# A change to a kernel

A Trainium2 kernel in Tile. Each change is traced through the code before it is run; then its result is given, and at the end why.

## The inputs

From the reference program:

~~~python
kernel_name = 'mk_macaron_d1_jaxref_r8_043eac'
_drawn_inputs = setup_inputs
def setup_inputs(seed: int=0):
    np.random.seed(seed)
    _w = jnp.asarray
    def _L0_attn_setup():
        import jax, jax.numpy as jnp
        import numpy as np
        from jax import lax
        N_EMBD = 128
        N_HEAD = 16
        HEAD_DIM = N_EMBD // N_HEAD
        EPS = 1e-06
        B, T = (4, 256)
        def _feature_map(x):
            return jax.nn.elu(x) + 1.0
        key = jax.random.key(seed)
        ks = jax.random.split(key, 5)
        scale = 1.0 / np.sqrt(N_EMBD)
        return {'x': jax.random.normal(ks[0], (B, T, N_EMBD), jnp.float32), 'W_attn': jax.random.normal(ks[1], (N_EMBD, 3 * N_EMBD), jnp.float32) * scale, 'b_attn': jax.random.normal(ks[2], (3 * N_EMBD,), jnp.float32) * 0.01, 'W_proj': jax.random.normal(ks[3], (N_EMBD, N_EMBD), jnp.float32) * scale, 'b_proj': jax.random.normal(ks[4], (N_EMBD,), jnp.float32) * 0.01}
    _L0_attn_in = _L0_attn_setup()
    def _L0_ffn_setup():
        import jax, jax.numpy as jnp
        import numpy as np
        B, S = (4, 64)
        H = 128
        I = 352
        E = 8
        K = 2
        IS = 176
        key = jax.random.key(seed)
        ks = jax.random.split(key, 8)
        def init(k, shape, fan_in):
            return (jax.random.normal(k, shape, jnp.float32) / np.sqrt(fan_in)).astype(jnp.float32)
        return {'hidden_states': jax.random.normal(ks[0], (B, S, H), jnp.float32), 'gate_w': init(ks[1], (H, E), H), 'Wg': init(ks[2], (E, H, I), H), 'Wu': init(ks[3], (E, H, I), H), 'Wd': init(ks[4], (E, I, H), I), 'Sg': init(ks[5], (H, IS), H), 'Su': init(ks[6], (H, IS), H), 'Sd': init(ks[7], (IS, H), IS)}
    _L0_ffn_in = _L0_ffn_setup()
    _d = {'L0_attn_x': _L0_attn_in['x'], 'L0_attn_W_attn': _L0_attn_in['W_attn'], 'L0_attn_b_attn': _L0_attn_in['b_attn'], 'L0_attn_W_proj': _L0_attn_in['W_proj'], 'L0_attn_b_proj': _L0_attn_in['b_proj'], 'L0_ffn_gate_w': _L0_ffn_in['gate_w'], 'L0_ffn_Wg': _L0_ffn_in['Wg'], 'L0_ffn_Wu': _L0_ffn_in['Wu'], 'L0_ffn_Wd': _L0_ffn_in['Wd'], 'L0_ffn_Sg': _L0_ffn_in['Sg'], 'L0_ffn_Su': _L0_ffn_in['Su'], 'L0_ffn_Sd': _L0_ffn_in['Sd']}
    _x0 = _d['L0_attn_x']
    _d['L0_attn_x'] = jax.random.normal(jax.random.fold_in(jax.random.key(seed), 1), (32, 256, 128), dtype=_x0.dtype)
    del _x0
    return _d
def setup_inputs(seed=0):
    import zlib
    import numpy as np
    out = dict(_drawn_inputs(seed))
    spreads = {}
    factors = {'L0_attn_b_attn': 3.526, 'L0_attn_b_proj': 3.795}
    for name, (base, spread) in spreads.items():
        noise = np.random.default_rng([zlib.crc32(name.encode()), seed]).standard_normal(out[name].shape)
        drawn = base * np.exp(spread * noise) if base else spread * noise
        out[name] = jnp.asarray(drawn.astype(out[name].dtype))
    for name, factor in factors.items():
        out[name] = (out[name] * factor).astype(out[name].dtype)
    return out
~~~

## The kernel

This version passes the check below. Parts that the changes do not touch are left out, as marked.

~~~python
import math
from contextlib import ExitStack
import concourse.bass as bass
import concourse.tile as tile
from concourse import mybir
from concourse._compat import with_exitstack
from concourse.ap import dram_disjoint_views
from concourse.bass import ds
from concourse.masks import make_identity, make_upper_triangular
FP = mybir.dt.float32
FR = mybir.dt.float32r
BF = mybir.dt.bfloat16
I32 = mybir.dt.int32
U32 = mybir.dt.uint32
AF = mybir.ActivationFunctionType
ALU = mybir.AluOpType
AX = mybir.AxisListType
P = 128
LN_EPS = 1e-5
DEN_EPS = 1e-6
N_HEAD = 16
HD = 8
E = 8
NT = 4
GROUPS = ((2, 0), (3, 0), (3, 0), (4, 2), (2, 3), (2, 3), (0, 4), (0, 2), (0, 2))
TAIL = True
XQ = 2
START = 3
WAFTER = 2
WPOOL = 3
PREP = 0
TAGS = {"gu": "gu", "e": "e", "o": "o"}
BANKS = {"gu": 2, "e": 2, "o": 4}
NEWTON = True
CAPS = {"ffn": 2, "attn": 2, "hi": 2, "ex": 1, "sh": 1, "y": 1, "pk": 2}
BUFS = {"x0": 3, "x1": 4, "x2": 3, "xn": 1, "xr": 3, "pk": 2, "kv": 2, "hT": 3, "hi": 2, "hTe": 3}
WIDTH = {"W": 1, "M": 4, "A": 2, "F": 2, "E": 1}
RATE = (1.1, 1.0, 0.9)
XR_ACT = False
@with_exitstack
def kernel_body(
    ctx: ExitStack,
    tc: tile.TileContext,
    x: bass.AP,
    w_attn: bass.AP,
    b_attn: bass.AP,
    w_proj: bass.AP,
    b_proj: bass.AP,
    gate_w: bass.AP,
# ... lines 50 to 56 left out
    groups=GROUPS,
):
    nc = tc.nc
    B, T, C = x.shape
    I = wg.shape[2]
    IS = sg.shape[1]
    NB = B // 2
    assert C == P and T == 2 * P and N_HEAD * HD == C and wg.shape[0] == E
    sizes = [sum(g) for g in groups]
    group_of = {}
    for f in range(2):
        order = [i for i, g in enumerate(groups) for _ in range(g[f])]
        assert len(order) == NB
        group_of.update({(f, n): i for n, i in enumerate(order)})
    assert max(sizes) <= 8
    K3 = 118
    CH = (0, 117, 234)
    KS = (117, 117, 118)
    ISH = IS // 2
    NW = 2 * IS + E
    CR = C + 1
    xv = x.rearrange("b (p s) d -> p b s d", s=2)
    ov = out.rearrange("b (p s) d -> p b s d", s=2)
    const = ctx.enter_context(tc.tile_pool(name="const", bufs=1))
    work = ctx.enter_context(tc.tile_pool(name="work", bufs=2))
    small = ctx.enter_context(tc.tile_pool(name="small", bufs=3))
    ps = ctx.enter_context(tc.tile_pool(name="ps", bufs=8, space=bass.MemoryType.PSUM))
    marks = {"pe": [], "sp": [], "fill": [], "act": []}
    def load_register(engine, key, back, ap, max_val, min_val=0):
        with ExitStack() as s:
            if len(marks[key]) >= back:
                s.enter_context(tc.issue_after(marks[key][-back]))
            return engine.value_load(ap, min_val=min_val, max_val=max_val)
    def psum(name, tag="o"):
        return ps.tile([P, 512], FP, tag=TAGS[tag], name=name, bufs=BANKS[TAGS[tag]])
    xd = [nc.dram_tensor(f"xd{f}", (NB, P, NT, C), FP, kind="Internal").ap() for f in range(2)]
    X = {}
    def load_x(n, stage):
        X[n] = work.tile([P, NT, C], FP, tag=f"x{stage}", name=f"x{stage}_{n}", bufs=BUFS[f"x{stage}"])
        if stage == 0:
            nc.sync.dma_start(
                X[n].rearrange("p (b s) d -> p b s d", s=2), xv[:, 2 * n : 2 * n + 2]
            )
        else:
            nc.sync.dma_start(X[n], xd[stage - 1][n])
    for n in range(BUFS["x0"]):
        load_x(n, 0)
    sh0 = work.tile([P, NW], FP, tag="qkv", name="sh0")
    nc.scalar.dma_start(sh0[:, 0:IS], sg)
    nc.scalar.dma_start(sh0[:, IS : 2 * IS], su)
    nc.scalar.dma_start(sh0[:, 2 * IS : NW], gate_w)
    sd_sb = const.tile([ISH, 2, C], FP, tag="sd", name="sd_sb")
    nc.scalar.dma_start(sd_sb, sd.rearrange("(c p) h -> p c h", c=2))
    ident = const.tile([P, P], FP, tag="ident", name="ident")
    make_identity(nc, ident)
    striu = const.tile([P, P], FP, tag="striu", name="striu")
    make_upper_triangular(nc, striu, val=1.0, diag=False)
    striu_b = const.tile([P, P], BF, tag="striu_b", name="striu_b")
    nc.vector.tensor_copy(striu_b, striu)
    ones_b = const.tile([P, P], BF, tag="ones_b", name="ones_b")
    nc.vector.memset(ones_b, 1.0)
    neg_half = const.tile([P, NT], FP, tag="nhalf", name="neg_half")
    nc.gpsimd.memset(neg_half, -0.5)
    NJX = 2 * NT * max(sizes) + E - 1
    iota_i = const.tile([P, NJX], I32, tag="iota_i", name="iota_i")
    nc.gpsimd.iota(iota_i, pattern=[[1, NJX]], base=0, channel_multiplier=0)
    iota = const.tile([P, NJX], FP, tag="iota", name="iota")
    nc.vector.tensor_copy(iota, iota_i)
    iota128 = const.tile([P, NJX], FP, tag="iota128", name="iota128")
    nc.vector.tensor_scalar_mul(iota128, iota, float(P))
    part_i = const.tile([P, 1], I32, tag="part_i", name="part_i")
    nc.gpsimd.iota(part_i, pattern=[[0, 1]], base=0, channel_multiplier=1)
    part_iota = const.tile([P, 1], FP, tag="part_iota", name="part_iota")
    nc.vector.tensor_copy(part_iota, part_i)
    part_iota128 = const.tile([P, 1], FP, tag="part_iota128", name="part_iota128")
    nc.vector.tensor_scalar_mul(part_iota128, part_iota, float(P))
    tri8 = const.tile([P, E, E], FP, tag="tri8", name="tri8")
    nc.vector.tensor_tensor(
        tri8,
        iota[:, 0:E].unsqueeze(2).to_broadcast([P, E, E]),
        iota[:, 0:E].unsqueeze(1).to_broadcast([P, E, E]),
        ALU.is_ge,
    )
    zero = const.tile([P, CR], FP, tag="zero", name="zero")
    nc.gpsimd.memset(zero, 0.0)
    one_row_f = work.tile([33, P], FP, tag="sv", name="one_row_f", bufs=1)
    nc.vector.memset(one_row_f, 1.0)
    one_row = const.tile([33, P], FR, tag="one_row", name="one_row")
    nc.vector.tensor_copy(one_row, one_row_f)
    capoff = {}
    for g in sorted(set(sizes)):
        caps = (NT * g + 1) * P
        t = const.tile([P, E], BF, tag=f"capoff{g}", name=f"capoff{g}")
        nc.vector.tensor_scalar_mul(t, iota[:, 0:E], float(caps // P))
        capoff[g] = t
    def split(hi, lo, src, engine=None):
        (engine.tensor_copy if engine else nc.scalar.copy)(hi, src)
        (engine or nc.vector).tensor_tensor(lo, src, hi, ALU.subtract)
    sh_hi = const.tile([P, NW], FR, tag="sh_hi", name="sh_hi")
    sh_lo = const.tile([P, NW], FR, tag="sh_lo", name="sh_lo")
    split(sh_hi, sh_lo, sh0)
    W_hi = const.tile([P, E, 2 * I], FR, tag="W_hi", name="W_hi")
    W_lo = const.tile([P, E, 2 * I], FR, tag="W_lo", name="W_lo")
    wd_sb = const.tile([K3, E, 3, C], FP, tag="wd", name="wd_sb")
    wa_hi = const.tile([P, 3 * C], FR, tag="wa_hi", name="wa_hi")
    wa_lo = const.tile([P, 3 * C], FR, tag="wa_lo", name="wa_lo")
    ba = const.tile([33, 3 * C], FR, tag="ba", name="ba")
    bp = const.tile([33, C], FR, tag="bp", name="bp")
    wp_sb = const.tile([P, C], FP, tag="wp", name="wp_sb")
    w0 = []
    for tag, bufs, n in (
        ("prod", 1, 1), ("kv", 2, 1), ("kv", 2, 1), ("pk", 2, 1), ("pk", 2, 1), ("ex", 1, 1), ("qkv", 2, 2)
    ):
        t = work.tile([P, n, 2 * I], FP, tag=tag, name=f"w0_{len(w0)}", bufs=bufs)
        w0 += [t[:, i, :] for i in range(n)]
    def load_weights():
        for e in range(E):
            nc.sync.dma_start(w0[e][:, 0:I], wg[e])
            nc.sync.dma_start(w0[e][:, I : 2 * I], wu[e])
        for c in range(3):
            nc.sync.dma_start(
                wd_sb[0 : KS[c], :, c, :],
                wd[:, CH[c] : CH[c] + KS[c], :].rearrange("e p h -> p e h"),
            )
        nc.sync.dma_start(wp_sb, w_proj)
    def prep_weights():
        load_weights()
        wa = work.tile([P, 3 * C], FP, tag="hi_e", name="w0_attn")
        nc.sync.dma_start(wa, w_attn)
        b0 = work.tile([33, 3 * C], FP, tag="lo_e", name="b0")
        p0 = work.tile([33, C], FP, tag="y_b", name="p0", bufs=1)
        for r in (0, 32):
            nc.sync.dma_start(b0[r : r + 1, :], b_attn.unsqueeze(0))
            nc.sync.dma_start(p0[r : r + 1, :], b_proj.unsqueeze(0))
        for e in range(E):
            if e < WPOOL:
                split(W_hi[:, e, :], W_lo[:, e, :], w0[e], nc.gpsimd)
                continue
            while len(marks["act"]) < WAFTER + e - WPOOL:
                yield 0, 0, 0.5
            with tc.issue_after(marks["act"][-1]):
                split(W_hi[:, e, :], W_lo[:, e, :], w0[e])
            yield 0, 1.0, 0.5
        split(wa_hi, wa_lo, wa)
        yield 0, 1.0, 4.0
        bz = work.tile([33, 3 * C], FP, tag="hi_e", name="bz")
        nc.vector.memset(bz, 0.0)
        nc.vector.tensor_copy(ba, bz)
        nc.vector.tensor_copy(ba[0:1, :], b0[0:1, :])
        bh = work.tile([33, 3 * C], FR, tag="lo_e", name="bh")
        nc.vector.tensor_copy(bh[32:33, :], b0[32:33, :])
        nc.vector.tensor_tensor(ba[32:33, :], b0[32:33, :], bh[32:33, :], ALU.subtract)
        nc.vector.tensor_copy(bp, bz[:, 0:C])
        nc.vector.tensor_copy(bp[0:1, :], p0[0:1, :])
        nc.vector.tensor_copy(bh[32:33, 0:C], p0[32:33, :])
        nc.vector.tensor_tensor(bp[32:33, :], p0[32:33, :], bh[32:33, 0:C], ALU.subtract)
        yield 0, 1.0, 4.0
# ... lines 214 to 216 left out
    def acquire(*keys):
        while any(live[k] >= (CAPS[k] if done or k != "ffn" else BUFS["xr"]) for k in keys):
            yield 0, 0, 0.25
        for k in keys:
            live[k] += 1
    def release(*keys):
        for k in keys:
            live[k] -= 1
    def layernorm(xt, name, xn):
        st = small.tile([P, NT, 6], FP, tag="st", name=f"st_{name}")
        mv = small.tile([P, NT, 2], FP, tag="mv", name=f"mv_{name}")
# ... lines 228 to 230 left out
        ve = small.tile([P, NT], FP, tag="ve", name=f"ve_{name}")
        nc.vector.tensor_scalar_add(ve, mv[:, :, 1], LN_EPS)
        rstd = small.tile([P, NT], FP, tag="rstd", name=f"rstd_{name}")
        if NEWTON:
# ... lines 235 to 237 left out
            t = small.tile([P, NT], FP, tag="nt", name=f"nt_{name}")
# ... lines 239 to 245 left out
        shift = small.tile([P, NT], FP, tag="shift", name=f"shift_{name}")
# ... lines 247 to 256 left out
    def transposed_split(src, name, tag):
        pt = psum(f"pt_{name}")
        for j in range(NT):
            nc.tensor.transpose(pt[:, j * P : (j + 1) * P], src[:, j, :], ident)
        hi = work.tile([P, NT, P], FR, tag=f"hi_{tag}", name=f"hi_{name}", bufs=BUFS["hi"])
        lo = work.tile([P, NT, P], FR, tag=f"lo_{tag}", name=f"lo_{name}", bufs=BUFS["hi"])
        split(hi.rearrange("p j d -> p (j d)"), lo.rearrange("p j d -> p (j d)"), pt)
        return hi, lo
    def matmul3(dst, hi, lo, w_hi, w_lo, start=True):
        nc.tensor.matmul(dst, hi, w_hi, start=start, stop=False)
        nc.tensor.matmul(dst, hi, w_lo, start=False, stop=False)
        nc.tensor.matmul(dst, lo, w_hi, start=False, stop=True)
    class Group:
        def __init__(self, number, n):
            self.n = self.left = n
            self.slot = {}
            self.name = f"{number}"
            nt = NT * self.n
            self.caps = (nt + 1) * P
            self.nj = 2 * nt + E - 1
            rows = E * self.caps + E * P
            self.xs = nc.dram_tensor(f"xs{self.name}", (rows, CR), FP, kind="Internal").ap()
            self.views = dram_disjoint_views(self.xs, 2 * nt + E + 1)
            self.ys = nc.dram_tensor(
                f"ys{self.name}", (self.nj, P, C), FP, kind="Internal"
            ).ap()
            def own(shape, dt, tag):
                return const.tile(shape, dt, tag=tag + self.name, name=tag + self.name)
            self.oh = own([P, nt, 2, E], BF, "oh")
            self.pos = own([P, nt, 2], I32, "pos")
            self.cpos = own([P, nt, 2], I32, "cpos")
            self.eri = own([P, 2], I32, "eri")
            self.runs = own([P, self.n, E], BF, "run")
            nc.sync.dma_start(self.views[2 * nt + E][E * self.caps : rows].rearrange(
                "(k p) d -> p k d", p=P), zero.unsqueeze(1).to_broadcast([P, E, CR]))
    def ffn_head(G, f, n):
        name = f"a{f}_{n}"
        xt = X[n]
        yield from acquire("ffn")
        xr = work.tile([P, 2, NT, CR], FP, tag="xr", name=f"xr_{name}", bufs=BUFS["xr"])
        xn = xr[:, 0, :, 0:C]
        yield from layernorm(xt, name, xn)
        yield from acquire("hi")
        hi, lo = transposed_split(xn, name, "a")
        xr_copy = nc.scalar.copy if XR_ACT else nc.vector.tensor_copy
        xr_copy(xr[:, 1, :, 0:C], xn)
        yield 0.43, 1.0, 1.8
        v8 = small.tile([P, NT, 8], FP, tag="v8", name=f"v8_{name}")
        i8 = small.tile([P, NT, 8], U32, tag="i8", name=f"i8_{name}")
        hT, hh = [], []
        yield from acquire("sh")
        for j in range(NT):
            ph = psum(f"ph_{name}_{j}")
            matmul3(ph[:, 0:NW], hi[:, j, :], lo[:, j, :], sh_hi, sh_lo)
            s = work.tile([P, IS], FP, tag="s_sh", name=f"s_{name}_{j}")
# ... lines 312 to 314 left out
            h = work.tile([P, IS], FP, tag="h_sh", name=f"h_{name}_{j}", bufs=4)
# ... lines 316 to 319 left out
        for i in range(0, NT, 2):
# ... lines 321 to 327 left out
            t = work.tile([ISH, 2, 2, P], FP, tag="hT_sh", name=f"hT_{name}_{i}", bufs=BUFS["hT"])
# ... lines 329 to 333 left out
        idx = small.tile([P, NT, 2], FP, tag="idx", name=f"idx_{name}")
        nc.vector.tensor_copy(idx, i8[:, :, 0:2])
        gap = small.tile([P, NT], FP, tag="gap", name=f"gap_{name}")
        nc.vector.tensor_tensor(gap, v8[:, :, 1], v8[:, :, 0], ALU.subtract)
        th = small.tile([P, NT], FP, tag="th", name=f"th_{name}")
# ... lines 339 to 348 left out
        m = small.tile([P, NT, E], BF, tag="m", name=f"m_{name}")
# ... lines 350 to 358 left out
        before = G.runs[:, slot - 1, :] if not first else None
# ... lines 360 to 374 left out
        with nc.allow_low_precision("counts up to the tiles of a group"):
            if first:
                nc.vector.tensor_reduce(run, m.rearrange("p j e -> p e j"), AX.X, ALU.add)
            else:
                rs = small.tile([P, E], BF, tag="rs", name=f"rs_{name}")
                nc.vector.tensor_reduce(rs, m.rearrange("p j e -> p e j"), AX.X, ALU.add)
                nc.vector.tensor_tensor(run, rs, before, ALU.add)
        rk = small.tile([P, NT, 2, E], FP, tag="rk", name=f"rk_{name}")
        nc.vector.tensor_tensor(rk, prv.unsqueeze(2).to_broadcast([P, NT, 2, E]), oh, ALU.mult)
        rf = small.tile([P, NT, 2], FP, tag="rf", name=f"rf_{name}")
        nc.vector.tensor_reduce(rf, rk, AX.X, ALU.add)
        nc.vector.tensor_copy(G.pos[:, t0 : t0 + NT, :], rf)
        for k, a in enumerate((-0.25, 0.25)):
            nc.vector.tensor_scalar(xr[:, k, :, C], th, a, 0.25, ALU.mult, ALU.add)
        yield 0.1, 0.9, 1.5
        for j in range(NT):
            for k in range(2):
                nc.gpsimd.indirect_dma_start(
                    out=G.views[2 * (t0 + j) + k],
                    out_offset=bass.IndirectOffsetOnAxis(
                        ap=G.pos[:, t0 + j, k : k + 1], axis=0
                    ),
                    in_=xr[:, k, j, :],
                    in_offset=None,
                )
        py = psum(f"py_{name}")
        for j in range(NT):
            for c in range(2):
                nc.tensor.matmul(
                    py[:, j * C : (j + 1) * C],
                    hT[j // 2][:, j % 2, c, :],
                    sd_sb[:, c, :],
                    start=c == 0,
                    stop=c == 1,
                )
        xf = xt.rearrange("p j d -> p (j d)")
        nc.vector.scalar_tensor_tensor(xf, py, 0.5, xf, ALU.mult, ALU.add)
        nc.sync.dma_start(xd[f][n], X.pop(n))
        release("ffn")
        yield 1.7, 0.6, 10.0
        G.left -= 1
        if not G.left:
            yield from group_end(G)
    def group_end(G):
        name = G.name
        nt = NT * G.n
        pc = psum(f"pc_{name}")
        nc.tensor.matmul(pc[:, 0:E], ones_b, G.runs[:, G.n - 1, :], start=True, stop=True)
        cnt = small.tile([P, E], FP, tag="cnt", name=f"cnt_{name}")
        nc.vector.tensor_copy(cnt, pc[:, 0:E])
        zp_f = small.tile([P, E], FP, tag="zp_f", name=f"zp_f{name}")
        nc.vector.scalar_tensor_tensor(
            zp_f, iota[:, 0:E], float(G.caps), cnt, ALU.mult, ALU.add
        )
        zp = small.tile([P, E], I32, tag="zp", name=f"zp_{name}")
        nc.vector.tensor_copy(zp, zp_f)
        for e in range(E):
            r = load_register(
                nc.sync, "fill", 8, zp[0:1, e : e + 1], e * G.caps + nt * P, e * G.caps
            )
            d = nc.sync.dma_start(G.views[2 * nt + e][ds(r, P), :], zero)
            marks["fill"].append(d.ins)
        big = work.tile([P, E, nt], FP, tag="ex", name=f"big1_{name}", bufs=1)
        nc.vector.tensor_tensor(
            big,
            cnt.unsqueeze(2).to_broadcast([P, E, nt]),
            iota128[:, 0:nt].unsqueeze(1).to_broadcast([P, E, nt]),
            ALU.is_gt,
        )
        ne = small.tile([P, E], FP, tag="ne", name=f"ne_{name}")
        nc.vector.tensor_reduce(ne, big, AX.X, ALU.add)
        cm = small.tile([P, E, E], FP, tag="cm", name=f"cm_{name}")
        nc.vector.tensor_tensor(cm, tri8, ne.unsqueeze(1).to_broadcast([P, E, E]), ALU.mult)
        cum = small.tile([P, E], FP, tag="cum", name=f"cum_{name}")
        nc.vector.tensor_reduce(cum, cm, AX.X, ALU.add)
        past = small.tile([P, E], FP, tag="past", name=f"past_{name}")
        nc.vector.tensor_scalar(past, cum, part_iota, None, ALU.is_le)
        er = small.tile([P, 2], FP, tag="er", name=f"er_{name}")
        nc.vector.tensor_reduce(er[:, 0:1], past, AX.X, ALU.add)
        step = small.tile([P, E], FP, tag="step", name=f"step_{name}")
# ... lines 455 to 457 left out
        nc.vector.tensor_tensor(er[:, 1:2], er[:, 1:2], part_iota128, ALU.add)
        nc.vector.tensor_scalar_min(er[:, 0:1], er[:, 0:1], float(E - 1))
        nc.vector.tensor_copy(G.eri, er)
        yield 0.1, 2.0, 2.0
        dl = small.tile([P, E], FP, tag="dl", name=f"dl_{name}")
        nc.vector.tensor_tensor(dl, cum, ne, ALU.subtract)
        nc.vector.tensor_scalar_mul(dl, dl, float(P))
        dl2 = small.tile([P, E], FP, tag="dl2", name=f"dl2_{name}")
        nc.vector.scalar_tensor_tensor(
            dl2, iota[:, 0:E], -float(G.caps), dl, ALU.mult, ALU.add
        )
        q = work.tile([P, nt, 2, E], FP, tag="ex", name=f"q_{name}", bufs=1)
        nc.vector.tensor_tensor(
            q,
            G.oh,
            dl2.unsqueeze(1).unsqueeze(1).to_broadcast([P, nt, 2, E]),
            ALU.mult,
        )
        qr = small.tile([P, nt, 2], FP, tag="qr", name=f"qr_{name}", bufs=1)
        nc.vector.tensor_reduce(qr, q, AX.X, ALU.add)
        pf = small.tile([P, nt, 2], FP, tag="pf", name=f"pf_{name}", bufs=1)
        nc.vector.tensor_copy(pf, G.pos)
# ... lines 480 to 482 left out
    def experts(G):
        name = G.name
        nj = G.nj
        quads = [list(range(q, min(q + 4, nj))) for q in range(0, nj, 4)]
        loaded, prepped = {}, {}
        def load(q):
            xq = work.tile([P, 4, CR], FP, tag="xq", name=f"xq_{name}_{q}", bufs=2)
            for i, j in enumerate(quads[q]):
                r = load_register(
                    nc.sync, "sp", 8, G.eri[j : j + 1, 1:2], E * G.caps + (E - 1) * P
                )
                d = nc.sync.dma_start(xq[:, i, :], G.xs[ds(r, P), :])
                marks["sp"].append(d.ins)
            loaded[q] = xq
        def prep(q):
            js = quads[q]
            xq = loaded.pop(q)
            w = len(js) * P
            pt = psum(f"ptq_{name}_{q}", "o" if TAIL and alone else "e")
            for i in range(len(js)):
                nc.tensor.transpose(pt[:, i * P : (i + 1) * P], xq[:, i, 0:C], ident)
            hi = work.tile([P, 4, P], FR, tag="hi_e", name=f"hiq_{name}_{q}")
            lo = work.tile([P, 4, P], FR, tag="lo_e", name=f"loq_{name}_{q}")
            split(
                hi.rearrange("p j d -> p (j d)")[:, 0:w],
                lo.rearrange("p j d -> p (j d)")[:, 0:w],
                pt[:, 0:w],
            )
            p = small.tile([P, 4], FP, tag="pq", name=f"pq_{name}_{q}")
            nc.vector.tensor_copy(p[:, 0 : len(js)], xq[:, 0 : len(js), C])
            prepped[q] = (hi, lo, p)
        hs, hTs, regs, yqs = {}, {}, {}, {}
        def gate_up(j):
            q, i = divmod(j, 4)
            hi, lo, _ = prepped[q]
            ev = load_register(nc.tensor, "pe", 3, G.eri[j : j + 1, 0:1], E - 1)
            regs[j] = ev
            tag = "o" if TAIL and alone and j % 2 else "gu"
            pg = psum(f"pg_{name}_{j}", tag)
            pu = psum(f"pu_{name}_{j}", tag)
            matmul3(
                pg[:, 0:I], hi[:, i, :], lo[:, i, :],
                W_hi[:, ds(ev, 1), 0:I], W_lo[:, ds(ev, 1), 0:I],
            )
            matmul3(
                pu[:, 0:I], hi[:, i, :], lo[:, i, :],
                W_hi[:, ds(ev, 1), I : 2 * I], W_lo[:, ds(ev, 1), I : 2 * I],
            )
            s = work.tile([P, I], FP, tag="s_e", name=f"s_{name}_{j}")
            nc.scalar.activation(s, pg[:, 0:I], AF.Silu)
            h = work.tile([P, I], FP, tag="h_e", name=f"h_{name}_{j}")
            nc.vector.tensor_tensor(h, s, pu[:, 0:I], ALU.mult)
            hs[j] = h
        def turn(j):
            h = hs.pop(j)
            pth = psum(f"pth_{name}_{j}", "e")
            for c in range(3):
                nc.tensor.transpose(
                    pth[0:K3, c * P : (c + 1) * P], h[:, CH[c] : CH[c] + K3], ident
                )
            hT = work.tile([K3, 3, P], FP, tag="hT_e", name=f"hT_{name}_{j}", bufs=BUFS["hTe"])
            nc.scalar.copy(hT.rearrange("p c d -> p (c d)"), pth[0:K3, 0 : 3 * P])
            hTs[j] = hT, pth
        def down(j):
            q, i = divmod(j, 4)
            js = quads[q]
            if i == 0:
                yqs[q] = work.tile([P, 4, C], FP, tag="yq", name=f"yq_{name}_{q}")
            p = prepped[q][2]
            hT, pth = hTs.pop(j)
            py = pth[:, 3 * P : 4 * P]
            ev = regs.pop(j)
            for c in range(3):
                mm = nc.tensor.matmul(
                    py,
                    hT[0 : KS[c], c, :],
                    wd_sb[0 : KS[c], ds(ev, 1), c, :],
                    start=c == 0,
                    stop=c == 2,
                )
            marks["pe"].append(mm.ins)
            yq = yqs[q]
            nc.scalar.activation(
                yq[:, i, :], py, AF.Copy, scale=p[:, i : i + 1]
            )
            if j == js[-1]:
                nc.sync.dma_start(
                    G.ys[js[0] : js[0] + len(js)].rearrange("j p d -> p j d"),
                    yq[:, 0 : len(js), :],
                )
        for q in range(XQ):
# ... lines 574 to 589 left out
    def combine(G, f, n, last):
        t0 = NT * G.slot[f, n]
        ysf = G.ys.rearrange("j p d -> (j p) d")
        xt = X[n]
        for k in range(2):
            for j in range(NT):
                nc.gpsimd.indirect_dma_start(
                    out=xt[:, j, :],
                    out_offset=None,
                    in_=ysf,
                    in_offset=bass.IndirectOffsetOnAxis(
                        ap=G.cpos[:, t0 + j, k : k + 1], axis=0
                    ),
                    compute_op=ALU.add,
                )
        yield 0, 0, 13.0
        if last:
            nc.sync.dma_start(
                ov[:, 2 * n : 2 * n + 2], xt.rearrange("p (b s) d -> p b s d", s=2)
            )
            yield 0, 0, 1.0
    def attention(n):
        name = f"b{n}"
        xt = X[n]
        yield from acquire("attn")
        xn = work.tile([P, NT, C], FP, tag="xn", name=f"xn_{name}", bufs=BUFS["xn"])
        yield from layernorm(xt, name, xn)
        yield from acquire("hi", "ex")
        hi, lo = transposed_split(xn, name, "a")
        yield 0.43, 0.6, 1.8
        qkv = work.tile([P, NT, 3 * C], FP, tag="qkv", name=f"qkv_{name}")
        ex = work.tile([P, NT, 2 * C], FP, tag="ex", name=f"ex_{name}", bufs=1)
        for j in range(NT):
            pq = psum(f"pq_{name}_{j}")
            nc.tensor.matmul(pq[:, 0 : 3 * C], one_row, ba, start=True, stop=False)
            matmul3(pq[:, 0 : 3 * C], hi[:, j, :], lo[:, j, :], wa_hi, wa_lo, start=False)
            nc.scalar.copy(qkv[:, j, :], pq[:, 0 : 3 * C])
            nc.scalar.activation(ex[:, j, :], pq[:, 0 : 2 * C], AF.Relu, scale=-1.0)
            yield 0.65, 0, 0.5 if j < NT - 1 else 1.5
        release("hi")
        nc.scalar.activation(ex, ex, AF.Exp, scale=-1.0)
        qk = qkv[:, :, 0 : 2 * C]
        nc.vector.scalar_tensor_tensor(qk, qk, 0.0, ex, ALU.max, ALU.add)
        release("ex")
        yield 0, 1.2, 4.0
        yield from acquire("y", "pk")
        HH = N_HEAD
        y = work.tile([P, NT, HH, HD], FP, tag="y_b", name=f"y_{name}", bufs=1)
        def heads(t, j, part):
            return t[:, j, part * C : (part + 1) * C].rearrange("p (h i) -> p h i", i=HD)
        def own_scores(b):
            je, jo = 2 * b, 2 * b + 1
            qq = work.tile([P, 3, HH, HD], FP, tag="qq", name=f"qq_{name}_{b}")
            for i, (a, c) in enumerate(((je, je), (jo, je), (jo, jo))):
                nc.gpsimd.tensor_tensor(qq[:, i], heads(qk, a, 0), heads(qk, c, 1), ALU.mult)
            return qq
        def sums(b):
            je, jo = 2 * b, 2 * b + 1
            kv = work.tile([P, 8 * C], FP, tag="kv", name=f"kv_{name}_{b}", bufs=BUFS["kv"])
            pk = work.tile([P, 9 * C], FP, tag="pk", name=f"pk_{name}_{b}", bufs=BUFS["pk"])
# ... lines 650 to 664 left out
        for b in range(2):
            je, jo = 2 * b, 2 * b + 1
            pk = pks[b]
            nd = work.tile([P, 2, HH, HD + 1], FP, tag="nd", name=f"nd_{name}_{b}")
            for part in range(3):
                pS = psum(f"pS_{name}_{b}_{part}")
                w = 512 if part < 2 else C
                nc.tensor.matmul(
                    pS[:, 0:w], striu, pk[:, part * 512 : part * 512 + w], start=True, stop=True
                )
                prod = work.tile([P, 2, w], FP, tag="prod", name=f"prod_{name}_{b}_{part}", bufs=1)
                hs = slice(part * HH // 2, (part + 1) * HH // 2) if part < 2 else slice(0, HH)
                for s, j in enumerate((je, jo)):
                    q = heads(qk, j, 0)
                    if part < 2:
                        nc.vector.tensor_tensor(
                            prod[:, s].rearrange("p (h j i) -> p h j i", j=HD, i=HD),
                            pS.rearrange("p (h j i) -> p h j i", j=HD, i=HD),
                            q[:, hs, :].unsqueeze(2).to_broadcast([P, HH // 2, HD, HD]),
                            ALU.mult,
                        )
# ... lines 686 to 713 left out
            sv = work.tile([P, 3, HH, HD + 1], FP, tag="sv", name=f"sv_{name}_{b}", bufs=1)
# ... lines 715 to 724 left out
            rden = small.tile([P, 2, HH], FP, tag="rden", name=f"rden_{name}_{b}")
            nc.vector.tensor_scalar_add(rden, nd[:, :, :, HD], DEN_EPS)
            nc.vector.reciprocal(rden, rden)
            nc.vector.tensor_tensor(
                y[:, je : jo + 1],
                nd[:, :, :, 0:HD],
                rden.unsqueeze(3).to_broadcast([P, 2, HH, HD]),
                ALU.mult,
            )
            release("pk")
            yield 0, 1.8, 1.0
        pyt = psum(f"pyt_{name}")
        for j in range(NT):
            nc.tensor.transpose(
                pyt[:, j * P : (j + 1) * P], y[:, j].rearrange("p h i -> p (h i)"), ident
            )
        yT = work.tile([P, NT, P], FP, tag="y_b", name=f"yT_{name}", bufs=1)
        nc.scalar.copy(yT.rearrange("p j d -> p (j d)"), pyt)
        yield 0.43, 0, 1.0
        po = psum(f"po_{name}")
        nc.tensor.matmul(
            po.rearrange("p (j d) -> p j d", j=NT),
            one_row,
            bp.unsqueeze(1).to_broadcast([33, NT, C]),
            start=True,
            stop=False,
        )
# ... lines 752 to 759 left out
    Gs = {}
    def group(f, n):
        i = group_of[f, n]
        if i not in Gs:
            Gs[i] = Group(i, sizes[i])
        return Gs[i]
    def head_block(n):
        G = group(0, n)
        if n >= BUFS["x0"]:
            load_x(n, 0)
        yield 0, 0, 3.0
        yield from ffn_head(G, 0, n)
    def middle_block(n):
        G = group(1, n)
        load_x(n, 1)
        yield from combine(group(0, n), 0, n, False)
        yield from attention(n)
        yield from ffn_head(G, 1, n)
    def final_block(n):
        load_x(n, 2)
        yield from combine(group(1, n), 1, n, True)
    lanes = {
        "W": [("W", 0, lambda n: prep_weights())],
        "M": [("M", n, middle_block) for n in range(NB)],
        "A": [("A", n, head_block) for n in range(NB)],
        "F": [("F", n, final_block) for n in range(NB)],
        "E": [("E", i, lambda i: experts(Gs[i])) for i in range(len(groups))],
    }
    active = []
    now = dve = 0.0
    def ready_at(kind, n):
        if kind in "MF":
            return done.get(("E", group_of["MF".index(kind), n]), math.inf)
        if kind == "E":
            return done.get(("route", n), math.inf)
        return 0.0
# ... lines 796 to 831 left out
_INS = [
# ... lines 833 to 845 left out
_OUTS = [((32, 256, 128), "float32")]
def kernel(**inputs):
# ... lines 848 to 854 left out
    for name in _INS:
        a = _np.ascontiguousarray(inputs[name])
        arrays[f"in_{name}_dram"] = a
        args.append(
            nc.dram_tensor(
# ... lines 860 to 862 left out
    for i, (shape, dtype) in enumerate(_OUTS):
        dt = _mybir.dt.from_np(_np.dtype(dtype))
        args.append(nc.dram_tensor(f"out_{i}_dram", shape, dt, kind="ExternalOutput").ap())
# ... lines 866 to 871 left out
~~~

## The check

Each version is built for the chip and then run in the instruction-level simulator with its race detector on. The run must end, and the outputs must be finite and agree with the reference within bounds. A version can fail by a data race, a semaphore race, a deadlock, NaN or inf, wrong values, a read of memory that it has not written, or a refusal by the build. The simulator fills memory that was never written with NaN and refuses most reads of bytes that still belong to an earlier tile. Tile gives a tile its slot at its first write; tiles of one tag take their slots in the order in which the code first writes them, while other ready work may be reordered; a deadlock over slots is found when the kernel is built.

## Change 1, to the kernel above

~~~diff
--- before.py
+++ after.py
@@ -74,7 +74,11 @@
     KS = (117, 117, 118)
     ISH = IS // 2
     NW = 2 * IS + E
-    CR = C + 1
+    CR = C + 2
+    assert groups[-1][0] == 0
+    LAST = len(groups) - 1
+    TAILN = groups[-1][1]
+    TROWS = TAILN * NT * P
     xv = x.rearrange("b (p s) d -> p b s d", s=2)
     ov = out.rearrange("b (p s) d -> p b s d", s=2)
     const = ctx.enter_context(tc.tile_pool(name="const", bufs=1))
@@ -130,6 +134,8 @@
     nc.vector.tensor_copy(part_iota, part_i)
     part_iota128 = const.tile([P, 1], FP, tag="part_iota128", name="part_iota128")
     nc.vector.tensor_scalar_mul(part_iota128, part_iota, float(P))
+    part_iota4 = const.tile([P, 1], FP, tag="part_iota4", name="part_iota4")
+    nc.vector.tensor_scalar_mul(part_iota4, part_iota, float(NT))
     tri8 = const.tile([P, E, E], FP, tag="tri8", name="tri8")
     nc.vector.tensor_tensor(
         tri8,
@@ -143,6 +149,14 @@
     nc.vector.memset(one_row_f, 1.0)
     one_row = const.tile([33, P], FR, tag="one_row", name="one_row")
     nc.vector.tensor_copy(one_row, one_row_f)
+    nc.vector.tensor_scalar_add(zero[:, C + 1 : CR], part_iota, float(TROWS))
+    place = const.tile([P, NT], FP, tag="place", name="place")
+    nc.vector.tensor_scalar(
+        place, iota[:, 0:NT], part_iota4, None, ALU.add
+    )
+    acc = [
+        nc.dram_tensor(f"acc{i}", (TROWS + P, C), FP, kind="Internal").ap() for i in range(2)
+    ]
     capoff = {}
     for g in sorted(set(sizes)):
         caps = (NT * g + 1) * P
@@ -268,6 +282,7 @@
         nc.tensor.matmul(dst, lo, w_hi, start=False, stop=True)
     class Group:
         def __init__(self, number, n):
+            self.number = number
             self.n = self.left = n
             self.slot = {}
             self.name = f"{number}"
@@ -287,8 +302,18 @@
             self.cpos = own([P, nt, 2], I32, "cpos")
             self.eri = own([P, 2], I32, "eri")
             self.runs = own([P, self.n, E], BF, "run")
+            if number == LAST:
+                nc.sync.dma_start(
+                    acc[1][0:TROWS].rearrange("(k p) d -> p k d", p=P),
+                    zero[:, 0:C].unsqueeze(1).to_broadcast([P, TAILN * NT, C]),
+                )
+                for a in acc:
+                    nc.sync.dma_start(a[TROWS : TROWS + P], zero[:, 0:C])
             nc.sync.dma_start(self.views[2 * nt + E][E * self.caps : rows].rearrange(
                 "(k p) d -> p k d", p=P), zero.unsqueeze(1).to_broadcast([P, E, CR]))
+    def block_of(a, n):
+        b = n - (NB - TAILN)
+        return a[b * NT * P : (b + 1) * NT * P].rearrange("(p j) d -> p j d", j=NT)
     def ffn_head(G, f, n):
         name = f"a{f}_{n}"
         xt = X[n]
@@ -384,6 +409,13 @@
         rf = small.tile([P, NT, 2], FP, tag="rf", name=f"rf_{name}")
         nc.vector.tensor_reduce(rf, rk, AX.X, ALU.add)
         nc.vector.tensor_copy(G.pos[:, t0 : t0 + NT, :], rf)
+        if G.number == LAST:
+            b = n - (NB - TAILN)
+            nc.vector.tensor_scalar_add(
+                xr[:, :, :, C + 1],
+                place.unsqueeze(1).to_broadcast([P, 2, NT]),
+                float(b * NT * P),
+            )
         for k, a in enumerate((-0.25, 0.25)):
             nc.vector.tensor_scalar(xr[:, k, :, C], th, a, 0.25, ALU.mult, ALU.add)
         yield 0.1, 0.9, 1.5
@@ -409,7 +441,10 @@
                 )
         xf = xt.rearrange("p j d -> p (j d)")
         nc.vector.scalar_tensor_tensor(xf, py, 0.5, xf, ALU.mult, ALU.add)
-        nc.sync.dma_start(xd[f][n], X.pop(n))
+        if G.number < LAST:
+            nc.sync.dma_start(xd[f][n], X.pop(n))
+        else:
+            nc.sync.dma_start(block_of(acc[0], n), X.pop(n))
         release("ffn")
         yield 1.7, 0.6, 10.0
         G.left -= 1
@@ -510,11 +545,15 @@
             )
             p = small.tile([P, 4], FP, tag="pq", name=f"pq_{name}_{q}")
             nc.vector.tensor_copy(p[:, 0 : len(js)], xq[:, 0 : len(js), C])
-            prepped[q] = (hi, lo, p)
+            at = None
+            if G.number == LAST:
+                at = small.tile([P, 4], I32, tag="at", name=f"at_{name}_{q}")
+                nc.vector.tensor_copy(at[:, 0 : len(js)], xq[:, 0 : len(js), C + 1])
+            prepped[q] = (hi, lo, p, at)
         hs, hTs, regs, yqs = {}, {}, {}, {}
         def gate_up(j):
             q, i = divmod(j, 4)
-            hi, lo, _ = prepped[q]
+            hi, lo = prepped[q][0:2]
             ev = load_register(nc.tensor, "pe", 3, G.eri[j : j + 1, 0:1], E - 1)
             regs[j] = ev
             tag = "o" if TAIL and alone and j % 2 else "gu"
@@ -548,7 +587,7 @@
             js = quads[q]
             if i == 0:
                 yqs[q] = work.tile([P, 4, C], FP, tag="yq", name=f"yq_{name}_{q}")
-            p = prepped[q][2]
+            p, at = prepped[q][2:]
             hT, pth = hTs.pop(j)
             py = pth[:, 3 * P : 4 * P]
             ev = regs.pop(j)
@@ -565,7 +604,15 @@
             nc.scalar.activation(
                 yq[:, i, :], py, AF.Copy, scale=p[:, i : i + 1]
             )
-            if j == js[-1]:
+            if G.number == LAST:
+                nc.gpsimd.indirect_dma_start(
+                    out=acc[j % 2],
+                    out_offset=bass.IndirectOffsetOnAxis(ap=at[:, i : i + 1], axis=0),
+                    in_=yq[:, i, :],
+                    in_offset=None,
+                    compute_op=ALU.add,
+                )
+            elif j == js[-1]:
                 nc.sync.dma_start(
                     G.ys[js[0] : js[0] + len(js)].rearrange("j p d -> p j d"),
                     yq[:, 0 : len(js), :],
@@ -776,8 +823,18 @@
         yield from attention(n)
         yield from ffn_head(G, 1, n)
     def final_block(n):
-        load_x(n, 2)
-        yield from combine(group(1, n), 1, n, True)
+        if group_of[1, n] < LAST:
+            load_x(n, 2)
+            yield from combine(group(1, n), 1, n, True)
+            return
+        t = [work.tile([P, NT, C], FP, tag="x2", name=f"t{i}_{n}", bufs=BUFS["x2"]) for i in range(2)]
+        for i in range(2):
+            nc.sync.dma_start(t[i], block_of(acc[i], n))
+        nc.vector.tensor_tensor(t[0], t[0], t[1], ALU.add)
+        nc.sync.dma_start(
+            ov[:, 2 * n : 2 * n + 2], t[0].rearrange("p (b s) d -> p b s d", s=2)
+        )
+        yield 0, 0.6, 3.0
     lanes = {
         "W": [("W", 0, lambda n: prep_weights())],
         "M": [("M", n, middle_block) for n in range(NB)],
~~~

### Trace

1. Hunks, in order.
- a. `CR = C + 2` = 130; `LAST` = 8, `TAILN` = 2, `TROWS` = 2·4·128 = 1024. Widens `zero`, `xr`, `xq`, `xs`.
- b. New const `part_iota4` [128,1].
- c. Vector write to `zero[:, 129:130]`; const `place` [128,4]; DRAM `acc0`, `acc1` of (1152,128).
- d. `self.number`.
- e. For group 8, sync DMAs from `zero[:, 0:C]` into `acc[1][0:1024]` and rows 1024:1152 of both.
- f. `block_of`.
- g. `ffn_head`: writes `xr[:, :, :, C + 1]` under `if G.number == LAST`.
- h. Group 8 stores `X` to `acc[0]` in place of `xd`.
- i. `prep`: tile `at` (I32, tag "at", pool `small`, 3 slots).
- j. `gate_up` and `down` unpack the longer tuple.
- k. `down`: group 8 scatter-adds `yq[:, i, :]` into `acc[j % 2]`.
- l. `final_block`: two "x2" tiles, an add, a store to `ov`.

2. Constants. NB = 32 // 2 = 16. `groups[-1]` = (0, 2), so the assert holds. The second entries give 0+0+0+2+3+3+4+2+2 = 16, so f = 1 blocks 14 and 15 belong to group 8, and b = n − 14 is 0 or 1. Group 8 has nt = 8, caps = 1152, nj = 23.

3. Who writes each column of `xr`, shape [128, 2, 4, 130]? The tile is new at every `ffn_head` call, tag "xr", 3 slots.
- Columns 0:128, k = 0: `layernorm` into `xn = xr[:, 0, :, 0:C]`.
- Columns 0:128, k = 1: `xr_copy(xr[:, 1, :, 0:C], xn)`.
- Column 128: `tensor_scalar(xr[:, k, :, C], th, a, 0.25, ...)`, both k.
- Column 129: only the new `tensor_scalar_add`, inside `if G.number == LAST`.
The reader is unconditional: `in_=xr[:, k, j, :]`, all 130 columns, for j in 0..3, k in 0..1.

4. Trips by hand. First head block: f = 0, n = 0, `group_of[0, 0]` = 0, so `G.number` = 0 ≠ 8 and the guard skips the write. The first scatter (j = 0, k = 0) reads bytes 0..519 of each partition of `xr_a0_0`; bytes 516..519 have no printed writer under that name. They hold either the NaN fill or what another tile left at that address. n = 1 and n = 2 (groups 0 and 1) behave alike. Middle trip, n = 3: the slot is reused from an earlier `xr` tile, and column 129 is again unwritten under the new name, so those bytes are not this tile's. Last trips, f = 1, n = 14 and 15: the write runs, with offsets 0 and 512, and the read is covered. Of 32 `ffn_head` calls, 30 read an unwritten column.

5. Can left-out lines cover it? Parts of `ffn_head` and `layernorm` are left out and are not guessed at. The diff does not touch them, in the passing version `xr` ended at column 128, and `layernorm` receives only the 0:C view. On the printed lines the gap is open on every schedule, starting at the first head block.

6. Where do those bytes go if the read is let through? The scatter is a plain copy into `xs0`; `load` brings `G.xs[ds(r, P), :]` into `xq`, 130 wide. `prep` uses `xq[:, i, 0:C]` and `xq[..., C]`; column 129 is read by an engine only under `G.number == LAST`. No output of groups 0..7 depends on it, so the fault is the read at the scatter itself, with NaN at most carried through DMAs.

7. `zero`. `gpsimd.memset(zero, 0.0)` covers 130 columns, then Vector overwrites column 129 with 1024 + p; both are accesses to one tile, which Tile tracks. `part_iota` is written earlier by `tensor_copy(part_iota, part_i)`. Columns 0:129 stay 0, so padding rows still carry input 0 and weight 0. `place` = j + 4p uses an fp32 [128,1] pointer scalar, legal on Vector.

8. Index against layout. `block_of` uses `"(p j) d -> p j d"` with j = 4, so row = 512b + 4p + j, equal to `place` + `b * NT * P`. Maximum 512 + 508 + 3 = 1023, exact in fp32; the copy to I32 loses nothing.

9. Are scatter indices unique within one DMA? The Trainium skill, "DMA: Bandwidth & Descriptors", states that a repeated destination index in one indirect scatter keeps a single writer's contribution. One tile j holds one expert's rows; a token picks two different experts, so it appears once. Padding: the fill writes `zero` partition p to row r + p with r = e·1152 + cnt; a tile holds only a consecutive run of fewer than 128 of these, indices 1024 upward, distinct. Empty tiles from the region past `E * self.caps` give 1024..1151. All lie below 1152 rows; the row offsets `er[:, 1:2]` are partly left out.

10. Accumulates beside each other. The same page warns that an accumulating DMA loses writes landing beside it unless the earlier DMA's semaphore is awaited. Tiles j = 0, 2, …, 22 hit `acc[0]`, j = 1, …, 21 hit `acc[1]`. Each names the whole tensor as `out`, not a `dram_disjoint_views` view, so each overlaps the one before on the same tensor, its zero fills and, for `acc[0]`, the store of step 1h; Tile generates the semaphores from that access history. A race here is possible only if that tracking misses DRAM writes, and it would come at the end of the run.

11. Initial contents. `acc[0]` rows 0:512 and 512:1024 come from the stores for n = 14, 15, which precede `group_end(G)` in trace order; rows 1024:1152 from the loop `for a in acc`. `acc[1]` is zeroed over 0:1024 and 1024:1152. Every accumulated byte has a writer.

12. `at` slots. nj = 23 gives 6 quads; `at` is written in `prep(q)` and last read by the scatter in `down` of that quad's last j, the same span as `p` plus DMA completion, with 3 slots. The driving loop of `experts` is left out, so the lead of `prep` cannot be counted. The removed `G.ys` store has no reader left, since `final_block` skips `combine` for group 8.

13. "x2" slots: 3, with `WIDTH["F"]` = 2. Blocks 14 and 15 want 4 tiles, but each traces loads, add and store before its only `yield`. Block 14's t1 frees after the add, t0 after the store, neither waiting on block 15. A still-open block 13 holds one slot with its store traced after `yield 0, 0, 13.0`; block 14 needs the other two and finishes without it. The cycle does not form.

14. Space. `xr` grows 32 B per slot, `xq` 16 B before padding, plus `place`, `part_iota4`, `at`: a few hundred bytes at most; the total cannot be formed.

15. Weighing. First and certain: the scatter of head block 0 reads `xr[:, 0, 0, 129]`, which nothing wrote; slot reuse repeats it on bytes not belonging to the new tile. A NaN report is the weaker alternative. The `acc` race and a space refusal are only possible. The forecast is a failure by a read of unwritten memory.

Verdict before the run: it reads memory that it has not written, or goes out of bounds (chance of passing: 10 in 100).

### Result

The version read memory that it had not written, or went out of bounds.

~~~text
RuntimeError: Attempt to read data for sbuf tensor xr_a0_0_195 (id: 63) accessed memory that's partially uninitialized
~~~

## Trying a fix

Steps 3 and 4 found this fault: `xr_a0_0` in the message is the `xr` tile of the first head block, f = 0 and n = 0. Column 129 is its unwritten part; 195 and id 63 are labels. The repair gives that column a finite value in every group other than the last.

~~~diff
--- before.py
+++ after.py
@@ -417,4 +417,6 @@
                 float(b * NT * P),
             )
+        else:
+            nc.vector.memset(xr[:, :, :, C + 1], 0.0)
         for k, a in enumerate((-0.25, 0.25)):
             nc.vector.tensor_scalar(xr[:, k, :, C], th, a, 0.25, ALU.mult, ALU.add)
~~~

With the `else`, all 130 columns of `xr` are written before each scatter in all 32 head calls, and groups 0 to 7 never use column 129 as an index. No space is added; 30 small Vector writes are. The remaining risk lies in group 8, which the first run did not reach: the overlapping accumulates into `acc` and the left-out row offsets. Their indices and initial contents hold on the printed lines, so a pass is likely. Chance of passing: 82 in 100.

The patched version passed the check.

The run confirms that writing column 129 in every head call closes the fault, and group 8's scatter-adds passed with it; the patched version was not run on a chip. The patch defines the bytes that the scatter reads, but no output of groups 0 to 7 uses them. For the outputs it therefore only quiets the check. It gives up no part of the change and costs 30 small Vector writes. Another place to mend is the width of `xs`, its fills, the scatter and the load, per group.

## Why change 1 failed

The rule comes from the check: the simulator refuses most reads of SBUF bytes that were never written, even where the value is only copied onward. Before the change, `CR = C + 1` ended each row at column C, and `tensor_scalar(xr[:, k, :, C], ...)` writes that column for both k, so the same full-width scatter was covered. On a chip the DMAs would merely copy the stray column, and `xq[:, 0 : len(js), C + 1]` is read for group 8 alone.

The trace in hindsight. The forecast was right. Step 3 decided it by setting the guarded write of column 129 against the unguarded scatter, and step 4 picked the first head block as the place. Both hold.

The failing version was built and reached the simulator, which settles the slot doubts of steps 12 and 13 and the space doubt of step 14. The patched version leaves the scatter-adds into `acc` of step 10 as they were and passed with the race detector on, so the race of step 15 did not appear. Step 5 rested on left-out lines not writing the column, which the message bears out. Step 9 rested on left-out lines for the expert choice and `er[:, 1:2]`, step 12 on the left-out loop of `experts`; the pass agrees with them but does not show those lines.

To carry over. When a tile gains a column that is written only under a condition, check every full-width read of it (`:` slices in DMAs included) on the paths where the condition is false. Either the column is written on those paths too, or the read width follows the same condition.
